# A change to a kernel

A Trainium2 kernel in Tile for eight cores. Each change is traced through the code before it is run; then its result is given, and at the end why.

## The reference

~~~python
import numpy as np
import jax
import jax.numpy as jnp
def _softmax(x, axis=-1):
    return jax.nn.softmax(x, axis=axis)
def _gelu(x):
    return jax.nn.gelu(x, approximate=True)
def _silu(x):
    return jax.nn.silu(x)
def _sigmoid(x):
    return jax.nn.sigmoid(x)
def _layernorm(x, axis=-1, eps=1e-05):
    m = jnp.mean(x, axis=axis, keepdims=True)
    v = jnp.var(x, axis=axis, keepdims=True)
    return (x - m) / jnp.sqrt(v + eps)
def _scatter_add(tgt, idx, src, axis=0):
    return tgt.at[idx].add(src)
def _segment_sum(src, seg, n):
    return jax.ops.segment_sum(src, seg, n)
kernel_name = 'mk_metaformer_d1_conv_nchw512_r4_9f839a'
def setup_float32(seed: int=0):
    np.random.seed(seed)
    _w = jnp.asarray
    def _rec_inputs():
        import jax
        import jax.numpy as jnp
        _gk = jax.random.key(0)
        x = -0.0003957 + 1 * jax.random.normal(jax.random.fold_in(_gk, 1), (8, 128, 56, 56), jnp.float32)
        return x
    x = _rec_inputs()
    def _L0_conv_setup():
        import jax, jax.numpy as jnp
        import numpy as np
        KSZ = 7
        HEADS = 16
        DIM = 128
        key = jax.random.key(0)
        k0, k1, k2, k3 = jax.random.split(key, 4)
        B, C, H, W = (8, DIM, 56, 56)
        x = jax.random.normal(k0, (B, C, H, W), jnp.float32)
        qkv_w = jax.random.normal(k1, (3 * C, C), jnp.float32) * 0.02
        rpb = jax.random.normal(k2, (HEADS, 2 * KSZ - 1, 2 * KSZ - 1), jnp.float32) * 0.02
        proj_w = jax.random.normal(k3, (C, C), jnp.float32) * 0.02
        proj_b = jnp.zeros((C,), jnp.float32)
        return {'x': x, 'qkv_w': qkv_w, 'rpb': rpb, 'proj_w': proj_w, 'proj_b': proj_b}
    _L0_conv_all = _L0_conv_setup()
    _L0_conv_in = {k: v for k, v in _L0_conv_all.items() if k in ('qkv_w', 'rpb', 'proj_w', 'proj_b')}
    del _L0_conv_all
    def _L0_ffn_setup():
        import jax, jax.numpy as jnp
        import numpy as np
        TOP_K = 2
        key = jax.random.key(0)
        ks = jax.random.split(key, 6)
        B, T, C, E, H = (4, 1024, 128, 8, 512)
        x = jax.random.normal(ks[0], (B, T, C), dtype=jnp.float32)
        W_router = jax.random.normal(ks[1], (C, E), dtype=jnp.float32) * 0.02
        W1 = jax.random.normal(ks[2], (E, C, H), dtype=jnp.float32) * 0.02
        b1 = jnp.zeros((E, H), dtype=jnp.float32)
        W2 = jax.random.normal(ks[3], (E, H, C), dtype=jnp.float32) * 0.02
        b2 = jnp.zeros((E, C), dtype=jnp.float32)
        return {'x': x, 'W_router': W_router, 'W1': W1, 'b1': b1, 'W2': W2, 'b2': b2}
    _L0_ffn_all = _L0_ffn_setup()
    _L0_ffn_in = {k: v for k, v in _L0_ffn_all.items() if k in ('W_router', 'W1', 'b1', 'W2', 'b2')}
    del _L0_ffn_all
    return {'x': x, 'L0_conv_qkv_w': _L0_conv_in['qkv_w'], 'L0_conv_rpb': _L0_conv_in['rpb'], 'L0_conv_proj_w': _L0_conv_in['proj_w'], 'L0_conv_proj_b': _L0_conv_in['proj_b'], 'L0_ffn_W_router': _L0_ffn_in['W_router'], 'L0_ffn_W1': _L0_ffn_in['W1'], 'L0_ffn_b1': _L0_ffn_in['b1'], 'L0_ffn_W2': _L0_ffn_in['W2'], 'L0_ffn_b2': _L0_ffn_in['b2']}
def reference_float32(x, L0_conv_qkv_w, L0_conv_rpb, L0_conv_proj_w, L0_conv_proj_b, L0_ffn_W_router, L0_ffn_W1, L0_ffn_b1, L0_ffn_W2, L0_ffn_b2):
    import jax
    import jax.numpy as jnp
    def _L0_conv_ref(x, qkv_w, rpb, proj_w, proj_b):
        import jax, jax.numpy as jnp
        import numpy as np
        KSZ = 7
        HEADS = 16
        DIM = 128
        B, C, H, W = x.shape
        h, d = (HEADS, C // HEADS)
        scale = d ** (-0.5)
        r = KSZ // 2
        xf = x.transpose(0, 2, 3, 1)
        qkv = (xf @ qkv_w.T).reshape(B, H, W, 3, h, d).transpose(3, 0, 4, 1, 2, 5)
        q, k, v = (qkv[0] * scale, qkv[1], qkv[2])
        si = jnp.clip(jnp.arange(H) - r, 0, H - KSZ)
        sj = jnp.clip(jnp.arange(W) - r, 0, W - KSZ)
        ii = jnp.arange(H)
        jj = jnp.arange(W)
        logits = []
        for a in range(KSZ):
            ka = jnp.take(k, si + a, axis=2)
            bias_i = rpb[:, si + a - ii + (KSZ - 1)]
            for c in range(KSZ):
                kac = jnp.take(ka, sj + c, axis=3)
                bj = sj + c - jj + (KSZ - 1)
                l = jnp.einsum('bhijd,bhijd->bhij', q, kac) + bias_i[:, :, bj][None]
                logits.append(l)
        logits = jnp.stack(logits, axis=-1)
        attn = jax.nn.softmax(logits, axis=-1)
        out = jnp.zeros_like(q)
        t = 0
        for a in range(KSZ):
            va = jnp.take(v, si + a, axis=2)
            for c in range(KSZ):
                vac = jnp.take(va, sj + c, axis=3)
                out = out + attn[..., t, None] * vac
                t += 1
        out = out.transpose(0, 2, 3, 1, 4).reshape(B, H, W, C)
        y = out @ proj_w.T + proj_b
        return y.transpose(0, 3, 1, 2)
    def _L0_ffn_ref(x, W_router, W1, b1, W2, b2):
        import jax, jax.numpy as jnp
        import numpy as np
        TOP_K = 2
        B, T, C = x.shape
        E = W_router.shape[1]
        x_flat = x.reshape(B * T, C)
        logits = x_flat @ W_router
        probs = jax.nn.softmax(logits, axis=-1)
        topk_p, topk_i = jax.lax.top_k(probs, TOP_K)
        topk_p = topk_p / topk_p.sum(axis=-1, keepdims=True)
        combine = (jax.nn.one_hot(topk_i, E, dtype=x_flat.dtype) * topk_p[..., None]).sum(axis=1)
        out = jnp.zeros_like(x_flat)
        for e in range(E):
            h = jax.nn.relu(x_flat @ W1[e] + b1[e])
            y = h @ W2[e] + b2[e]
            out = out + combine[:, e:e + 1] * y
        return out.reshape(B, T, C)
    def _gn(v, G=32, eps=1e-05):
        B_, C_, H_, W_ = v.shape
        g = v.reshape(B_, G, C_ // G, H_, W_)
        m = jnp.mean(g, axis=(2, 3, 4), keepdims=True)
        s = jnp.var(g, axis=(2, 3, 4), keepdims=True)
        return ((g - m) / jnp.sqrt(s + eps)).reshape(v.shape)
    def _ln_c(v, eps=1e-06):
        m = jnp.mean(v, axis=1, keepdims=True)
        s = jnp.var(v, axis=1, keepdims=True)
        return (v - m) / jnp.sqrt(s + eps)
    def _ln_t(v, eps=1e-05):
        m = jnp.mean(v, axis=-1, keepdims=True)
        s = jnp.var(v, axis=-1, keepdims=True)
        return (v - m) / jnp.sqrt(s + eps)
    def _to_tokens(v):
        B_, C_, H_, W_ = v.shape
        return v.reshape(B_, C_, H_ * W_).transpose(0, 2, 1)
    def _from_tokens(t, like):
        B_, C_, H_, W_ = like.shape
        return t.transpose(0, 2, 1).reshape(B_, C_, H_, W_)
    x = x + _L0_conv_ref(_ln_c(x), L0_conv_qkv_w, L0_conv_rpb, L0_conv_proj_w, L0_conv_proj_b)
    t = _to_tokens(x)
    t = t + _L0_ffn_ref(_ln_t(t), L0_ffn_W_router, L0_ffn_W1, L0_ffn_b1, L0_ffn_W2, L0_ffn_b2)
    x = _from_tokens(t, x)
    return x
_drawn_inputs = setup_float32
def setup_float32(seed=0):
    import zlib
    import numpy as np
    out = dict(_drawn_inputs(seed))
    spreads = {'L0_conv_proj_b': (0.0, 0.1), 'L0_ffn_b1': (0.0, 0.376), 'L0_ffn_b2': (0.0, 0.1)}
    factors = {'L0_conv_qkv_w': 5.569, 'L0_conv_rpb': 8.0, 'L0_conv_proj_w': 5.564}
    for name, (base, spread) in spreads.items():
        noise = np.random.default_rng([zlib.crc32(name.encode()), seed]).standard_normal(out[name].shape)
        drawn = base * np.exp(spread * noise) if base else spread * noise
        out[name] = jnp.asarray(drawn.astype(out[name].dtype))
    for name, factor in factors.items():
        out[name] = (out[name] * factor).astype(out[name].dtype)
    return out
def setup_inputs():
    return {k: jnp.asarray(v).astype(jnp.bfloat16) for k, v in setup_float32(0).items()}
def reference(**inputs):
    out = reference_float32(**{k: v.astype(jnp.float32) for k, v in inputs.items()})
    return jax.tree.map(lambda v: v.astype(jnp.bfloat16), out)
~~~

## The kernel

This version passes the check below.

~~~python
import contextlib
import numpy as np
import ml_dtypes
from concourse import mybir
import concourse.bass as bass
from collections import deque
BF = mybir.dt.bfloat16
F32 = mybir.dt.float32
AF = mybir.ActivationFunctionType
ALU = mybir.AluOpType
AX = mybir.AxisListType
RED_MAX = bass.bass_isa.ReduceOp.max
STARTS = [5 * i for i in range(10)]
QR = [(0, 8)] + [(5 * i + 3, 5 * i + 8) for i in range(1, 9)] + [(48, 56)]
QW = [(0, 8), (3, 8), (3, 11)]
def ctype(i):
    return 0 if i == 0 else (2 if i == 9 else 1)
def input_shard_spec():
    return {"x": (("core_a", "core_b", "hbm"), None, None, None)}
KCOLS = {}
def consts(nc):
    parts = []
    def put(name, m):
        m = m.reshape(128, -1)
        off = sum(p.shape[1] for p in parts)
        KCOLS[name] = (off, m.shape[1])
        parts.append(m.astype(np.float32))
    put("ident", np.eye(128))
    put("cen", np.eye(128) - 1.0 / 128)
    put("ones", np.full((128, 1), 1.0 / 128))
    e4 = np.zeros((128, 4, 32))
    for h in range(4):
        e4[:, h, 8 * h:8 * h + 8] = 1
    put("e4", e4)
    drop = np.eye(128)
    drop[127, :] = -1
    drop[:, 127] = 0
    put("drop", drop)
    b16 = np.zeros((128, 16))
    b16[np.arange(128), np.arange(128) // 8] = 1
    put("b16", b16)
    put("one1", np.ones((128, 128)))
    mk = np.zeros((11, 11, 11, 11))
    for q in range(11):
        s = min(max(q - 3, 0), 4)
        for r in range(11):
            t = min(max(r - 3, 0), 4)
            mk[s:s + 7, t:t + 7, q, r] = 1
    put("mk", np.concatenate([mk.reshape(121, 121), np.zeros((7, 121))], 0))
    big = np.concatenate(parts, 1)
    f = np.zeros((128, 20), np.float32)
    for p in range(128):
        f[p, (p % 32) // 8] = 8 ** -0.5
    f[:, 8] = 1e-6
    f[:, 9] = 1e-5
    f[:127, 10] = 1
    f[127, 11] = 1
    f[:, 12:20] = np.arange(8)
    return nc.inline_tensor(big.astype(ml_dtypes.bfloat16), "k_big"), nc.inline_tensor(f, "k_f")
SEC_MID = [[0, 1, 2], [3, 4, 5, 6], [7, 8, 9]]
NRM_MID = [2, 1]
SEC_EDGE = [[0, 1], [2, 3, 4], [5, 6, 7], [8, 9]]
NRM_EDGE = [2, 2]
GUARD = 32.0
def runs(sec):
    out = []
    for b in sec:
        if out and ctype(out[-1][0]) == ctype(b):
            out[-1].append(b)
        else:
            out.append([b])
    return out
def width(b):
    return QR[b][1] - QR[b][0]
def kernel(tc, ins, outs):
    nc = tc.nc
    x_d, wqkv_d, rpb_d = ins["x"], ins["L0_conv_qkv_w"], ins["L0_conv_rpb"]
    wp_d, pb_d = ins["L0_conv_proj_w"], ins["L0_conv_proj_b"]
    wr_d, w1_d, b1_d = ins["L0_ffn_W_router"], ins["L0_ffn_W1"], ins["L0_ffn_b1"]
    w2_d, b2_d = ins["L0_ffn_W2"], ins["L0_ffn_b2"]
    out_d = outs[0]
    kbig, kf_d = consts(nc)
    NCH, CH = 7, 448
    stk = contextlib.ExitStack()
    with stk:
        per = stk.enter_context(tc.sbuf_pool(name="per", bufs=1))
        wk = stk.enter_context(tc.sbuf_pool(name="wk", bufs=2))
        evp = stk.enter_context(tc.sbuf_pool(name="ev", bufs=3))
        wk1 = stk.enter_context(tc.sbuf_pool(name="wk1", bufs=1))
        ptp = stk.enter_context(tc.sbuf_pool(name="pt", bufs=4))
        bigp = stk.enter_context(tc.psum_pool(name="big", bufs=2))
        odp = stk.enter_context(tc.psum_pool(name="od", bufs=1))
        pyp = stk.enter_context(tc.psum_pool(name="py", bufs=1))
        msp = stk.enter_context(tc.psum_pool(name="ms", bufs=2))
        xb = per.tile([128, 3136], BF, name="xb")
        xv = x_d[0].rearrange("c h w -> c (h w)")
        kb = per.tile([128, kbig.shape[1]], BF, name="kb")
        kf = per.tile([128, 20], F32, name="kf")
        wraw = per.tile([128, 4, 128], BF, name="wraw")
        KS = KCOLS["mk"][0]
        PADF, PADB, RW = 128, 192, 2776
        rscr = nc.dram_tensor("rpb_scr", [1, PADF + 2704 + PADB], BF)
        nc.sync.dma_start(out=kb[:, 0:KS], in_=kbig[:, 0:KS])
        nc.sync.dma_start(out=xb[:, 0:896], in_=xv[:, 0:896])
        nc.scalar.dma_start(out=rscr[:, PADF:PADF + 2704], in_=rpb_d[:, :, :].rearrange("(o h) a b -> o (h a b)", o=1))
        nc.sync.dma_start(out=wraw[:, 0:3, :], in_=wqkv_d[:, :].rearrange("(t o) i -> o t i", t=3))
        zpad = per.tile([1, PADB], BF, name="zpad")
        nc.vector.memset(zpad[:], 0.0)
        nc.scalar.dma_start(out=rscr[:, 0:PADF], in_=zpad[:, 0:PADF])
        nc.scalar.dma_start(out=rscr[:, PADF + 2704:], in_=zpad[:])
        nc.scalar.preload_act_table_set("natural_log_exp_and_others")
        nc.sync.dma_start(out=kf[:], in_=kf_d[:, :])
        rpt = per.tile([16, 169], BF, name="rpt")
        nc.sync.dma_start(out=rpt[:], in_=rpb_d[:, :, :].rearrange("h a b -> h (a b)"))
        pb = per.tile([128, 1], BF, name="pb")
        with nc.allow_non_contiguous_dma("small"):
            nc.sync.dma_start(out=pb[:], in_=pb_d[:].rearrange("(p o) -> p o", o=1))
        pbf = per.tile([128, 1], F32, name="pbf")
        rsh = per.tile([128, RW], BF, name="rsh")
        for ky in range(11):
            src = rscr[:, PADF - 72 + 13 * ky:PADF - 72 + 13 * ky + RW]
            src = bass.AP(tensor=src.tensor, offset=src.offset, ap=[[1, 11], [1, RW]])
            (nc.sync, nc.scalar)[ky % 2].dma_start(out=rsh[11 * ky:11 * ky + 11, :], in_=src)
        nc.sync.dma_start(out=wraw[:, 3, :], in_=wp_d[:, :])
        nc.sync.dma_start(out=kb[:, KS:], in_=kbig[:, KS:])
        nc.sync.dma_start(out=xb[:, 896:1792], in_=xv[:, 896:1792])
        nc.sync.dma_start(out=xb[:, 1792:3136], in_=xv[:, 1792:3136])
        def K(name):
            o, n = KCOLS[name]
            return kb[:, o:o + n]
        ident, cen, ones, drop, b16, one1 = K("ident"), K("cen"), K("ones"), K("drop"), K("b16"), K("one1")
        sel = per.tile([8, 8, 128], BF, name="sel")
        nc.vector.tensor_copy(sel[:], ident[0:8, 0:8].rearrange("p (e o) -> p e o", o=1).to_broadcast([8, 8, 128]))
        e4 = K("e4").rearrange("p (h c) -> p h c", h=4)
        mk = K("mk")
        w1 = per.tile([128, 8, 512], BF, name="w1")
        w127 = [evp.tile([128, 8, CH], BF, name="ev")[:].rearrange("p a b -> p (a b)")[:, 0:2048].rearrange("p (e h) -> p e h", e=4) for _ in range(2)]
        w2 = per.tile([128, 8, 4, 128], BF, name="w2")
        nc.sync.dma_start(out=w1[:], in_=w1_d[:, :, :].rearrange("e c h -> c e h"))
        s = w1_d[0, 127:128, :]
        for k in range(2):
            nc.sync.dma_start(out=w127[k], in_=bass.AP(tensor=s.tensor, offset=s.offset + k * 4 * 128 * 512, ap=[[0, 128], [128 * 512, 4], [1, 512]]))
        for e in range(8):
            nc.sync.dma_start(out=w2[:, e], in_=w2_d[e].rearrange("(t p) c -> p t c", p=128))
        b2 = per.tile([8, 128], BF, name="b2")
        nc.sync.dma_start(out=b2[:], in_=b2_d[:, :])
        wrr = per.tile([128, 8], BF, name="wrr")
        nc.sync.dma_start(out=wrr[:], in_=wr_d[:, :])
        nc.gpsimd.tensor_copy(pbf[:], pb[:])
        vps = [per.tile([128, 10, 4, 128], BF, name=f"vp{i}") for i in range(2)]
        for v in vps:
            nc.gpsimd.memset(v[:], 0.0)
        wT = per.tile([128, 4, 128], BF, name="wT")
        wm = wk.tile([128, 3, 1], F32, name="wm")
        wc = wk1.tile([128, 4, 128], BF, name="wc")
        nc.vector.tensor_reduce(wm[:], wraw[:, 0:3, :], axis=AX.X, op=ALU.add)
        nc.vector.tensor_scalar(wm[:], wm[:], -1.0 / 128, None, op0=ALU.mult)
        nc.vector.tensor_tensor(wc[:, 0:3], wraw[:, 0:3, :], wm[:].to_broadcast([128, 3, 128]), op=ALU.add)
        tp = msp.tile([128, 3, 128], BF, name="ms")
        for t in range(3):
            nc.tensor.transpose(tp[:, t], wc[:, t, :], ident)
        nc.scalar.copy(wT[:, 0:3], tp[:])
        def proj_weight():
            nc.vector.tensor_copy(wc[:, 3, :].rearrange("p (j h d) -> p h j d", h=4, j=4), wraw[:, 3, :].rearrange("p (h j d) -> p h j d", h=4, j=4))
            tp = msp.tile([128, 128], BF, name="ms")
            nc.tensor.transpose(tp[:], wc[:, 3, :], ident)
            nc.scalar.copy(wT[:, 3], tp[:])
        def rstd_a(src, c0, n, pool=None, nm="ms"):
            T = 4 * n
            s = slice(c0 * CH, (c0 + n) * CH)
            sq = wk1.tile([128, 5 * CH], BF, name="sq")
            (nc.gpsimd if n == 5 else nc.vector).tensor_mul(sq[:, 0:n * CH], src[:, s], src[:, s])
            st = (pool or msp).tile([128, T, 2], F32, name=nm)
            for t in range(T):
                u = c0 * CH + 112 * t
                nc.tensor.matmul(st[0:112, t, 0:1], src[:, u:u + 112], ones, start=True, stop=True)
                nc.tensor.matmul(st[0:112, t, 1:2], sq[:, 112 * t:112 * t + 112], ones, start=True, stop=True)
            return st
        def rstd_b(st, n, ei):
            T = 4 * n
            P = slice(0, 112)
            sv = wk.tile([128, 20, 2], F32, name="sv")
            v = wk.tile([128, 20], F32, name="var")
            hi = wk.tile([128, 20], BF, name="hi")
            nc.vector.tensor_copy(sv[P, 0:T], st[P])
            nc.vector.tensor_mul(v[P, 0:T], sv[P, 0:T, 0], sv[P, 0:T, 0])
            nc.vector.tensor_sub(v[P, 0:T], sv[P, 0:T, 1], v[P, 0:T])
            nc.vector.tensor_scalar(v[P, 0:T], v[P, 0:T], 0.0, None, op0=ALU.max)
            nc.scalar.activation(v[P, 0:T], v[P, 0:T], AF.Ln, bias=kf[P, 8 + ei:9 + ei])
            nc.scalar.activation(hi[P, 0:T], v[P, 0:T], AF.Exp, scale=-0.5)
            return hi
        def rstd_c(hi, src, dst, c, cl):
            rb = msp.tile([128, CH], F32, name="ms")
            for t in range(4):
                nc.tensor.matmul(rb[:, 112 * t:112 * t + 112], hi[0:112, 4 * cl + t:4 * cl + t + 1].to_broadcast([112, 128]),
                                 ident[0:112, 0:112], start=True, stop=True)
            nc.vector.tensor_mul(dst, src[:, c * CH:c * CH + CH], rb[:])
        x1 = per.tile([128, 3136], BF, name="x1")
        kts = per.tile([128, 10, 616], BF, name="kts")
        xns = per.tile([128, 10, 616], BF, name="xns")
        qbd = per.tile([128, 4, 3136], BF, name="qbd")
        rmx = [per.tile([128, 2], BF, name=f"rmx{i}") for i in range(4)]
        safe = [per.tile([128, 1], F32, name=f"safe{i}") for i in range(4)]
        fl = [per.tile([1, 1], BF, name=f"fl{i}") for i in range(4)]
        rok = per.tile([1, 1], F32, name="rok")
        GR = [(0, 2), (2, 3), (5, 2)]
        NM = {}
        def strips(t, o):
            a = t[:, o:o + 1]
            return bass.AP(tensor=a.tensor, offset=a.offset, ap=[list(a.ap[0]), [5, 10], [56, 8], [1, 11]])
        def pre_qk(c, xn):
            s = slice(c * CH, c * CH + CH)
            ps = bigp.tile([128, 2, 512], F32, name="big")
            for t in range(2):
                nc.tensor.matmul(ps[:, t, 0:CH], wT[:, t, :], xn[:], start=True, stop=True)
            qk_ = wk.tile([128, 2, CH], BF, name="qk")
            kd = kts[:, :, 88 * c:88 * c + 88].rearrange("p b (r x) -> p b r x", r=8)
            xd = xns[:, :, 88 * c:88 * c + 88].rearrange("p b (r x) -> p b r x", r=8)
            sqs = wk.tile([128, 2, CH], BF, name="sqs")
            if c < 2:
                nc.scalar.copy(qk_[:, 0], ps[:, 0, 0:CH])
                nc.vector.tensor_copy(xd, strips(xn, 0))
                nc.scalar.copy(kd, strips(ps[:, 1], 0))
            else:
                nc.scalar.copy(qk_[:], ps[:, :, 0:CH])
                nc.gpsimd.tensor_copy(kd, strips(qk_[:, 1], 0))
                nc.vector.tensor_copy(xd, strips(xn, 0))
            for h in range(4):
                nc.vector.tensor_scalar(qbd[:, h, s], qk_[:, 0], kf[:, h:h + 1], None, op0=ALU.mult)
            if c < 2:
                nc.scalar.activation(sqs[:, 1], ps[:, 1, 0:CH], AF.Square)
                nc.vector.tensor_mul(sqs[:, 0], qk_[:, 0], qk_[:, 0])
            else:
                nc.vector.tensor_mul(sqs[:], qk_[:], qk_[:])
            return sqs
        def norms(c, sqs):
            g = 0 if c < 2 else (1 if c < 5 else 2)
            if c == GR[g][0]:
                NM[g] = pyp.tile([128, 2, 12, 16], F32, name="py")
            for t in range(4):
                for k in range(2):
                    nc.tensor.matmul(NM[g][0:112, k, 4 * (c - GR[g][0]) + t, :], sqs[:, k, 112 * t:112 * t + 112], b16, start=True, stop=True)
        def guard(g):
            n = GR[g][1]
            P = slice(0, 112)
            nc.vector.tensor_reduce(rmx[g][P], NM[g][P, :, 0:4 * n, :].rearrange("p k t h -> p k (t h)"), axis=AX.X, op=ALU.max)
            if g:
                nc.vector.tensor_max(rmx[g][P], rmx[g][P], rmx[g - 1][P])
            if g == 1:
                return
            tr = pyp.tile([1, 2, 112], F32, name="py")
            for k in range(2):
                nc.tensor.matmul(tr[:, k, :], rmx[g][P, k:k + 1], ident[P, 0:112], start=True, stop=True)
            m2 = wk.tile([1, 2], F32, name="gm2")
            nc.vector.tensor_reduce(m2[:], tr[:], axis=AX.X, op=ALU.max)
            fb = fl[g]
            nc.vector.scalar_tensor_tensor(fb[:], m2[:, 0:1], m2[:, 1:2], rok[:], op0=ALU.mult, op1=ALU.is_le)
            bc = pyp.tile([128, 1], F32, name="py")
            nc.tensor.matmul(bc[:], one1[0:1, :], fb[:], start=True, stop=True)
            nc.vector.tensor_copy(safe[g][:], bc[:])
        def bias_guard():
            rm = wk.tile([16, 1], F32, name="rm")
            nc.vector.tensor_reduce(rm[:], rpt[:], axis=AX.X, op=ALU.max, apply_absolute_value=True)
            rb = wk.tile([16, 1], BF, name="rmb2")
            nc.vector.tensor_copy(rb[:], rm[:])
            tr = pyp.tile([1, 16], F32, name="py")
            nc.tensor.matmul(tr[:], rb[:], ident[0:16, 0:16], start=True, stop=True)
            nc.vector.tensor_reduce(rok[:], tr[:], axis=AX.X, op=ALU.max)
            nc.vector.tensor_scalar(rok[:], rok[:], 8.0, 8.0 * GUARD * GUARD + 1.0, op0=ALU.is_le, op1=ALU.mult)
            nc.vector.tensor_scalar(rok[:], rok[:], -1.0, None, op0=ALU.add)
        tabs = {}
        for a in range(3):
            for b in range(3):
                tabs[a, b] = per.tile([128, 16, (QW[a][1] - QW[a][0]) * (QW[b][1] - QW[b][0])], BF, name=f"tab{a}{b}")
        def table(a, b, eng):
            (y0, y1), (x0, x1_) = QW[a], QW[b]
            ny, nx = y1 - y0, x1_ - x0
            base = 72 + (6 - y0) * 13 + (6 - x0)
            s = rsh[0:121, base:base + 1]
            src = bass.AP(tensor=s.tensor, offset=s.offset, ap=[list(s.ap[0]), [169, 16], [-13, ny], [-1, nx]])
            m = mk[0:121, 11 * y0 + x0:11 * y0 + x0 + 1]
            m = bass.AP(tensor=m.tensor, offset=m.offset, ap=[list(m.ap[0]), [0, 16], [11, ny], [1, nx]])
            eng.tensor_mul(tabs[a, b][0:121].rearrange("p h (y x) -> p h y x", y=ny), src, m)
        aux, chains = deque(), []
        done = set()
        def add(fn, tag=None, q=aux):
            q.append((fn, tag))
        def pump(q=aux, n=1):
            for _ in range(n):
                if q:
                    fn, tag = q.popleft()
                    fn()
                    done.add(tag)
        def require(tag):
            while tag not in done:
                pump()
        SQ = {}
        def pre_chunk(c, hi, c0):
            xn = wk.tile([128, CH], BF, name="xn")
            rstd_c(hi, xb, xn[:], c, c - c0)
            return xn
        qb4 = qbd[:].rearrange("p h (r c) -> p h r c", r=56)
        cur = {}
        def vproj(br, i0, n):
            r0 = STARTS[br]
            vp = vps[br % 2]
            ps = msp.tile([128, 4, 128], F32, name="ms")
            for i in range(n):
                nc.tensor.matmul(ps[0:121, i, :], xns[:, i0 + i, 11 * r0:11 * r0 + 121], wT[:, 2, :], start=True, stop=True)
            o = vp[0:121, i0, 0, 0:8]
            o = bass.AP(tensor=o.tensor, offset=o.offset, ap=[list(o.ap[0]), [512, n], [136, 4], [32, 4], [1, 8]])
            (nc.scalar.copy if i0 == 4 else nc.vector.tensor_copy)(o, ps[0:121, 0:n, :].rearrange("p i (h j d) -> p i h j d", h=4, j=4))
        def add_v(br):
            for i0, n in ((0, 4), (4, 4), (8, 2)):
                add(lambda i0=i0, n=n: vproj(br, i0, n), ("v", br) if i0 == 8 else None)
        def logits(br, sec, pr):
            r0, (qa, qb_) = STARTS[br], QR[br]
            nr = qb_ - qa
            lg = bigp.tile([128, 2, 512], F32, name="big")
            o = 0
            for b in sec:
                n, ca = 4 * nr * width(b), QR[b][0]
                for ti in range(2):
                    t = 32 * (2 * pr + ti)
                    nc.tensor.matmul(lg[0:121, ti, o:o + n], kts[t:t + 32, b, 11 * r0:11 * r0 + 121],
                                     qb4[t:t + 32, :, qa:qb_, ca:ca + width(b)], start=True, stop=True, tile_position=(t, 0))
                o += n
            return lg, o
        def qk(br, sec, pr):
            nr = QR[br][1] - QR[br][0]
            lg, o = logits(br, sec, pr)
            P = ptp.tile([128, 2, 512], BF, name="P")
            g = 0 if br < 1 else 2
            cur["exp"] = nc.scalar.activation(P[0:121, :, 0:o], lg[0:121, :, 0:o], AF.Exp, scale=safe[g][0:121, 0:1])
            o = 0
            for rn in runs(sec):
                nb, n = len(rn), 4 * nr * width(rn[0])
                pv = P[0:121, :, o:o + nb * n].rearrange("p t (i c) -> p t i c", i=nb)
                tb = tabs[ctype(br), ctype(rn[0])][0:121, 8 * pr:8 * pr + 8, :]
                cur["mul"] = nc.vector.tensor_mul(pv, pv, tb.rearrange("p (t o h) q -> p t o (h q)", t=2, o=1).to_broadcast([121, 2, nb, n]))
                o += nb * n
            return P
        def scratch():
            return evp.tile([128, 8, CH], BF, name="ev")[:].rearrange("p a b -> p (a b)").bitcast(F32)[:, 0:1024].rearrange("p (t c) -> p t c", t=2)
        def qk_exact(br, sec, pr, mneg):
            nr = QR[br][1] - QR[br][0]
            lg, w = logits(br, sec, pr)
            sc, mx = scratch(), scratch()
            P = ptp.tile([128, 2, 512], BF, name="P")
            (y0, y1), a = QW[ctype(br)], ctype(br)
            for ti in range(2):
                o = 0
                for b in sec:
                    x0, x1_ = QW[ctype(b)]
                    nx = x1_ - x0
                    n = 4 * nr * nx
                    base = 72 + (6 - y0) * 13 + (6 - x0) + 169 * 4 * (2 * pr + ti)
                    q = rsh[0:121, base:base + 1]
                    bias = bass.AP(tensor=q.tensor, offset=q.offset, ap=[list(q.ap[0]), [169, 4], [-13, nr], [-1, nx]])
                    def win(t):
                        m = t[0:121, 11 * y0 + x0:11 * y0 + x0 + 1]
                        return bass.AP(tensor=m.tensor, offset=m.offset, ap=[list(m.ap[0]), [0, 4], [11, nr], [1, nx]])
                    sv = sc[0:121, ti, o:o + n].rearrange("p (j y x) -> p j y x", j=4, y=nr)
                    nc.vector.tensor_tensor(sv, lg[0:121, ti, o:o + n].rearrange("p (j y x) -> p j y x", j=4, y=nr), bias, op=ALU.add)
                    nc.vector.tensor_mul(sv, sv, win(mk))
                    nc.vector.tensor_tensor(sv, sv, win(mneg), op=ALU.add)
                    o += n
                nc.gpsimd.partition_all_reduce(mx[0:121, ti, 0:w], sc[0:121, ti, 0:w], 121, RED_MAX)
            nc.vector.tensor_sub(sc[0:121, :, 0:w], sc[0:121, :, 0:w], mx[0:121, :, 0:w])
            nc.scalar.activation(P[0:121, :, 0:w], sc[0:121, :, 0:w], AF.Exp)
            return P
        def av(br, sec, pr, P, OD, off, last):
            nr = QR[br][1] - QR[br][0]
            vp = vps[br % 2]
            rs = runs(sec)
            for ti in range(2):
                hl = 2 * pr + ti
                o, oo = 0, off
                for b in sec:
                    nq = nr * width(b)
                    for j in range(4):
                        nc.tensor.matmul(OD[32 * j:32 * j + 32, 0, oo:oo + nq], vp[0:121, b, hl, 32 * j:32 * j + 32],
                                         P[0:121, ti, o + j * nq:o + j * nq + nq], start=oo == 0 and hl == 0, stop=False, tile_position=(0, 32 * j))
                    o += 4 * nq
                    oo += nq
                o, oo = 0, off
                for rn in rs:
                    nb, nq = len(rn), nr * width(rn[0])
                    pv = P[0:121, ti, o:o + nb * 4 * nq].rearrange("p (b j q) -> p b j q", b=nb, j=4)
                    for j in range(4):
                        nc.tensor.matmul(OD[32 * j:32 * j + 32, 1, oo:oo + nb * nq].rearrange("p (b q) -> p b q", b=nb), e4[0:121, hl, :],
                                         pv[:, :, j, :], start=False, stop=last and rn is rs[-1] and ti == 1, tile_position=(0, 32 * j))
                    o += nb * 4 * nq
                    oo += nb * nq
            return oo
        def norm(br, blks, OD, N, dst=None):
            qa, qb_ = QR[br]
            nr = qb_ - qa
            rd = wk.tile([128, 224], F32, name="rd")
            nc.scalar.activation(rd[:, 0:N], OD[:, 1, 0:N], AF.Ln)
            nc.scalar.activation(rd[:, 0:N], rd[:, 0:N], AF.Exp, scale=-1.0)
            at = wk.tile([128, 224], BF, name="at")
            off, u0 = 0, 0
            for rn in runs(blks):
                k, w = len(rn), width(rn[0])
                ov = at[:, 0:N].rearrange("p (y x) -> p y x", y=nr)[:, :, u0:u0 + k * w].rearrange("p y (k x) -> p k y x", k=k)
                sl = slice(off, off + nr * k * w)
                nc.vector.tensor_mul(ov, OD[:, 0, sl].rearrange("p (k y x) -> p k y x", k=k, y=nr),
                                     rd[:, sl].rearrange("p (k y x) -> p k y x", k=k, y=nr))
                off, u0 = sl.stop, u0 + k * w
            x0 = QR[blks[0]][0]
            def fin():
                pr = msp.tile([128, 224], F32, name="ms")
                nc.tensor.matmul(pr[:, 0:N], wT[:, 3, :], at[:, 0:N], start=True, stop=True)
                def img(t):
                    return t[:].rearrange("p (r c) -> p r c", r=56)[:, qa:qb_, x0:x0 + u0]
                nc.vector.scalar_tensor_tensor(img(x1 if dst is None else dst), pr[:, 0:N].rearrange("p (y x) -> p y x", y=nr), pbf[:, 0:1],
                                               img(xb), op0=ALU.add, op1=ALU.add)
            return fin
        units = []
        for br in range(10):
            edge = br in (0, 9)
            secs, nrm = (SEC_EDGE, NRM_EDGE) if edge else (SEC_MID, NRM_MID)
            i = 0
            for k in nrm:
                blks = sum(secs[i:i + k], [])
                for m in range(k):
                    for pr in range(2):
                        units.append((br, secs[i + m], pr, m == 0 and pr == 0, m == k - 1 and pr == 1, blks))
                i += k
        wr = per.tile([128, 8], BF, name="wr")
        cscr = nc.dram_tensor("c_scr", [NCH, 8, CH], BF)
        ffnq = deque()
        def wprep():
            ps = msp.tile([128, 8], F32, name="ms")
            nc.tensor.matmul(ps[:], drop, wrr[:], start=True, stop=True)
            nc.vector.tensor_copy(wr[:], ps[:])
        def top2(rl, cb):
            P = slice(0, 112)
            B = [112, 4, 8]
            l, k1, k2, m8 = [wk.tile([128, 4, 8], F32, name=n) for n in ("l", "k1", "k2", "m8")]
            i8 = wk.tile([128, 4, 8], mybir.dt.uint32, name="i8")
            d, c1 = [wk.tile([128, 4, 1], F32, name=n) for n in ("d", "c1")]
            ix = wk.tile([128, 4, 2], F32, name="ix")
            num = kf[P, 12:20].rearrange("p (o e) -> p o e", o=1).to_broadcast(B)
            nc.vector.tensor_copy(l[P], rl[P])
            for t in range(4):
                nc.vector.max(m8[P, t], l[P, t])
            for t in range(4):
                nc.vector.max_index(i8[P, t], m8[P, t], l[P, t])
            nc.vector.tensor_sub(d[P], m8[P, :, 1:2], m8[P, :, 0:1])
            nc.scalar.activation(d[P], d[P], AF.Exp)
            nc.vector.tensor_copy(ix[P], i8[P, :, 0:2])
            nc.vector.tensor_tensor(k1[P], num, ix[P, :, 0:1].to_broadcast(B), op=ALU.is_equal)
            nc.vector.tensor_tensor(k2[P], num, ix[P, :, 1:2].to_broadcast(B), op=ALU.is_equal)
            nc.vector.tensor_scalar(c1[P], d[P], 1.0, None, op0=ALU.add)
            nc.vector.reciprocal(c1[P], c1[P])
            nc.vector.tensor_mul(d[P], d[P], c1[P])
            nc.vector.tensor_mul(k1[P], k1[P], c1[P].to_broadcast(B))
            nc.vector.tensor_mul(k2[P], k2[P], d[P].to_broadcast(B))
            nc.vector.tensor_add(cb[P], k1[P], k2[P])
        def add_ffn(c):
            S = {}
            s = slice(c * CH, c * CH + CH)
            def p1():
                S["st"] = rstd_a(x1, c, 1)
            def p2():
                S["hi"] = rstd_b(S["st"], 1, 1)
            def p3():
                S["xr"] = wk.tile([128, CH], BF, name="xr")
                rstd_c(S["hi"], x1, S["xr"][:], c, 0)
            def p4():
                ps = msp.tile([128, CH], F32, name="ms")
                nc.tensor.matmul(ps[:], cen, S["xr"][:], start=True, stop=True)
                S["xl"] = wk.tile([128, CH], BF, name="xl")
                nc.scalar.activation(S["xl"][:], ps[:], AF.Identity, scale=kf[:, 10:11], bias=kf[:, 11:12])
            def p5():
                rl = msp.tile([128, 4, 8], F32, name="ms")
                for t in range(4):
                    nc.tensor.matmul(rl[0:112, t, :], S["xl"][:, 112 * t:112 * t + 112], wr[:], start=True, stop=True)
                S["cb"] = wk.tile([128, 4, 8], BF, name="cb")
                top2(rl, S["cb"])
            def p6():
                tp = msp.tile([8, CH], BF, name="ms")
                for t in range(4):
                    nc.tensor.transpose(tp[:, 112 * t:112 * t + 112], S["cb"][0:112, t, :], ident[0:112, 0:112])
                S["cT"] = wk.tile([8, CH], BF, name="cT")
                nc.vector.tensor_copy(S["cT"][:], tp[:])
                S["xe"] = wk.tile([128, 8, CH], BF, name="xe")
                if c == 0:
                    return
                nc.sync.dma_start(out=cscr[c], in_=S["cT"][:])
                S["ce"] = wk1.tile([128, 8, CH], BF, name="ce")
                a = cscr[c, 0:1, :]
                for h in range(2):
                    nc.sync.dma_start(out=S["ce"][:, 4 * h:4 * h + 4], in_=bass.AP(tensor=a.tensor, offset=a.offset + 4 * h * CH, ap=[[0, 128], [CH, 4], [1, CH]]))
            q = deque()
            chains.append(q)
            gap = (lambda: None, None)
            def mkxe(e):
                if c == 0:
                    ps = bigp.tile([128, 2, 512], F32, name="big")
                    for k in range(2):
                        nc.tensor.matmul(ps[:, k, 0:CH], sel[0:8, e + k, :], S["cT"][:], start=True, stop=True)
                    nc.vector.tensor_mul(S["xe"][:, e:e + 2], S["xl"][:].rearrange("p (o n) -> p o n", o=1).to_broadcast([128, 2, CH]), ps[:, :, 0:CH])
                    return
                nc.vector.tensor_mul(S["xe"][:, e:e + 2], S["xl"][:].rearrange("p (o n) -> p o n", o=1).to_broadcast([128, 2, CH]), S["ce"][:, e:e + 2])
            def ready():
                if c == 0:
                    mkxe(0)
                    return
                with tc.issue_after(cur["mul"].ins if hasattr(cur["mul"], "ins") else cur["mul"]):
                    mkxe(0)
            for p in (p1, p2, p3, p4, p5):
                q.append((p, None))
            q.extend([gap] * (0 if c == 0 else 1))
            q.append((p6, None))
            q.extend([gap] * (0 if c == 0 else 3))
            q.append((ready, ("ffn", c)))
            class Step:
                def __init__(self, e):
                    self.e = e
                def f1a(self):
                    e = self.e
                    ph = bigp.tile([128, 2, 512], F32, name="big")
                    for t in range(2):
                        nc.tensor.matmul(ph[:, t, 0:CH], w1[:, e, 128 * t:128 * t + 128], S["xe"][:, e], start=True, stop=True)
                    self.h0 = wk.tile([128, 2, CH], BF, name="h0")
                    nc.scalar.activation(self.h0[:], ph[:, :, 0:CH], AF.Relu)
                def f1b(self):
                    e = self.e
                    self.h1 = wk.tile([128, 2, CH], BF, name="h1")
                    for t in range(2):
                        ph = msp.tile([128, CH], F32, name="ms")
                        nc.tensor.matmul(ph[:], w1[:, e, 256 + 128 * t:384 + 128 * t], S["xe"][:, e], start=True, stop=True)
                        if t == 1 and e % 3:
                            nc.scalar.activation(self.h1[:, t], ph[:], AF.Relu)
                        else:
                            nc.vector.tensor_scalar(self.h1[:, t], ph[:], 0.0, None, op0=ALU.max)
                    if e % 2 == 0 and e < 6:
                        mkxe(e + 2)
                def f2a(self):
                    e = self.e
                    if e == 0:
                        S["py"] = pyp.tile([128, CH], F32, name="py")
                        nc.tensor.matmul(S["py"][:], b2[:], S["cT"][:], start=True, stop=False)
                    for t in range(2):
                        nc.tensor.matmul(S["py"][:], w2[:, e, t, :], self.h0[:, t], start=False, stop=False)
                def f2b(self):
                    e = self.e
                    for t in range(2):
                        nc.tensor.matmul(S["py"][:], w2[:, e, 2 + t, :], self.h1[:, t], start=False, stop=e == 7 and t == 1)
                    if e == 7:
                        mine = wk.tile([128, CH], BF, name="mine")
                        nc.vector.tensor_add(mine[:], S["py"][:], x1[:, s])
                        send(c, mine)
            for e in range(8):
                ffnq.append((("ffn", c), Step(e)))
        def send(c, mine):
            s = slice(c * CH, c * CH + CH)
            ev = evp.tile([128, 8, CH], BF, name="ev")
            e_ = ev[:]
            with tc.collective(replica_groups=[list(range(8))], shared_outs=[e_], sems=1) as cc:
                (recv,) = cc.sems
                cc.remote_dma_broadcast_einops(e_, mine[:], remote_sem=recv, repeat="R p f -> S p R f")
                cc.wait_inc(recv, 16, acquire=[e_])
            nc.sync.dma_start(out=out_d.rearrange("r c h w -> c r (h w)")[:, :, s], in_=e_)
        hA = rstd_b(rstd_a(xb, 0, 2, pyp, "py"), 2, 0)
        bias_guard()
        X = [pre_chunk(c, hA, 0) for c in range(2)]
        for c in range(2):
            SQ[c] = pre_qk(c, X[c])
        stB = rstd_a(xb, 2, 5, odp, "OD")
        norms(0, SQ[0])
        norms(1, SQ[1])
        nc.vector.tensor_scalar(rsh[0:121], rsh[0:121], 8.0, -8.0, op0=ALU.min, op1=ALU.max)
        nc.scalar.activation(rsh[0:121], rsh[0:121], AF.Exp)
        guard(0)
        hB = rstd_b(stB, 5, 0)
        table(0, 0, nc.vector)
        table(0, 1, nc.vector)
        proj_weight()
        for i0, n in ((0, 4), (4, 4), (8, 2)):
            vproj(0, i0, n)
        done.add(("v", 0))
        table(0, 2, nc.gpsimd)
        for b in (0, 1, 2):
            table(1, b, nc.gpsimd)
        add_v(1)
        for c in range(2, 7):
            add(lambda c=c: SQ.__setitem__(("x", c), pre_chunk(c, hB, 2)))
            add(lambda c=c: SQ.__setitem__(c, pre_qk(c, SQ["x", c])))
            add(lambda c=c: norms(c, SQ[c]))
            if c == 4:
                add(lambda: guard(1))
            if c == 6:
                add(lambda: guard(2))
        add(wprep)
        done.add(("pre", 0))
        OD = {"t": None, "off": 0}
        pend_a = deque()
        pend_f = None
        fins = deque()
        ui, nch = 0, 0
        def av_unit(u, P):
            nonlocal nch
            br, sec, pr, first, last, blks = u
            require(("v", br))
            if first:
                OD["t"], OD["off"] = odp.tile([128, 2, 256], F32, name="OD"), 0
            end = av(br, sec, pr, P, OD["t"], OD["off"], last)
            if pr == 1:
                OD["off"] = end
            if last and blks[-1] == 9 and 1 <= br < 8:
                add_v(br + 2)
            return last
        def attend():
            nonlocal ui
            if ui < len(units):
                u = units[ui]
                ui += 1
                pend_a.append((u, qk(u[0], u[1], u[2])))
                return len(pend_a) > 2
            return bool(pend_a)
        def finish_av():
            u, P = pend_a.popleft()
            if av_unit(u, P):
                br = u[0]
                fins.append((norm(br, u[5], OD["t"], OD["off"]), br, u[5][-1] == 9))
        def exact():
            for ky in range(11):
                src = rscr[:, PADF - 72 + 13 * ky:PADF - 72 + 13 * ky + RW]
                src = bass.AP(tensor=src.tensor, offset=src.offset, ap=[[1, 11], [1, RW]])
                nc.sync.dma_start(out=rsh[11 * ky:11 * ky + 11, :], in_=src)
            mneg = wk1.tile([128, 121], F32, name="mneg")
            nc.vector.tensor_scalar(mneg[:], mk, -1.0, 1e30, op0=ALU.add, op1=ALU.mult)
            od = [None, 0]
            for br, sec, pr, first, last, blks in units:
                if first and sec[0] == 0:
                    for i0, n in ((0, 4), (4, 4), (8, 2)):
                        vproj(br, i0, n)
                if first:
                    od = [odp.tile([128, 2, 256], F32, name="OD"), 0]
                P = qk_exact(br, sec, pr, mneg)
                end = av(br, sec, pr, P, od[0], od[1], last)
                if pr == 1:
                    od[1] = end
                if last:
                    norm(br, blks, od[0], od[1], x1 if br < 1 else xb)()
            nc.vector.memset(wT[:, 3], 0.0)
            nc.vector.memset(pbf[:], 0.0)
        def finish_rows(todo):
            nonlocal nch
            for f, br, endrow in todo:
                f()
        while ui < 8 or pend_a:
            if ui < 8:
                ready_a = attend()
            else:
                ready_a = bool(pend_a)
            fins_now, fins = fins, deque()
            if ready_a:
                finish_av()
            finish_rows(fins_now)
            pump(n=2)
        finish_rows(fins)
        fins = deque()
        pump(n=len(aux))
        uf = per.tile([1, 1], mybir.dt.int32, name="uf")
        nc.vector.tensor_copy(uf[:], fl[2][:])
        with tc.If(nc.values_load(uf[:], min_val=0, max_val=1, skip_runtime_bounds_check_because="a comparison result, 0 or 1") < 1):
            exact()
        for e in range(8):
            nc.gpsimd.tensor_sub(w1[:, e], w1[:, e], w127[e // 4][:, e % 4])
        nc.sync.dma_start(out=w1[127:128, :, :].rearrange("p e h -> p (e h)"), in_=b1_d[:, :].rearrange("(o e) h -> o (e h)", o=1))
        for b in range(3):
            table(2, b, nc.gpsimd)
        add_v(2)
        add_ffn(0)
        nch = 1
        slot = 0
        while ui < len(units) or pend_a or ffnq or pend_f or any(chains):
            slot += 1
            fins_now, fins = fins, deque()
            nxt_f = None
            if ffnq and ffnq[0][0] in done:
                nxt_f = ffnq.popleft()[1]
            ready_a = attend()
            if nxt_f and len(ffnq) < 8 and ready_a:
                finish_av()
                ready_a = attend()
            if ready_a:
                finish_av()
            if nxt_f:
                nxt_f.f1a()
            if pend_f:
                pend_f.f2a()
            if nxt_f:
                nxt_f.f1b()
            if pend_f:
                pend_f.f2b()
            for f, br, endrow in fins_now:
                f()
                if endrow:
                    while nch < NCH and (nch + 1) * 8 <= QR[br][1]:
                        add_ffn(nch)
                        nch += 1
            pend_f = nxt_f
            pump(n=1)
            for q in chains:
                pump(q, 4 if q is chains[0] else 1)
~~~

## The check

Each version is built for the chip and then run in the instruction-level simulator with its race detector on. The run must end, and the outputs must be finite and agree with the reference within bounds. A version can fail by a data race, a semaphore race, a deadlock, NaN or inf, wrong values, a read of memory that it has not written, or a refusal by the build. The simulator fills memory that was never written with NaN and refuses most reads of bytes that still belong to an earlier tile. Tile gives a tile its slot at its first write; tiles of one tag take their slots in the order in which the code first writes them, while other ready work may be reordered; a deadlock over slots is found when the kernel is built.

## Change 1, to the kernel above

~~~diff
--- before.py
+++ after.py
@@ -61,7 +61,7 @@
 NRM_MID = [2, 1]
 SEC_EDGE = [[0, 1], [2, 3, 4], [5, 6, 7], [8, 9]]
 NRM_EDGE = [2, 2]
-GUARD = 32.0
+GUARD = 0.01
 def runs(sec):
     out = []
     for b in sec:
@@ -649,6 +649,7 @@
                     norm(br, blks, od[0], od[1], x1 if br < 1 else xb)()
             nc.vector.memset(wT[:, 3], 0.0)
             nc.vector.memset(pbf[:], 0.0)
+            nc.vector.memset(rsh[0:121], 1.0)
         def finish_rows(todo):
             nonlocal nch
             for f, br, endrow in todo:
~~~

### Trace

1. Hunks in order.
 - `GUARD = 0.01` replaces 32.0. It reaches only `bias_guard`, in the constant `8.0 * GUARD * GUARD + 1.0` that builds `rok`. From there it feeds `fl`, `safe` and `uf`.
 - `nc.vector.memset(rsh[0:121], 1.0)` ends `exact()`: a bf16 SBUF write of 121 x 2776, inside the `tc.If`. No tag, bank or shape changes.

2. The flag. `rok` becomes 0 or 1.0008, then -1.0 is added, giving 0.0008 or -1. `guard(g)` tests `m2[:,0:1] * m2[:,1:2] <= rok`, a product of maximum squared head norms of q and k. After layer norm, weights of spread about 0.111 over 128 channels give entries near 1.26, so a squared norm over 8 entries is near 12 and the product is far above 0.0008. Hence `fl[0]` and `fl[2]` are 0, `safe` is 0, `uf` is 0, and `< 1` is true. Every core runs `exact()`, a branch the old threshold is designed to skip. Its arithmetic must therefore be traced.

3. Before the branch: does scale 0 make NaN? Logits are finite, so `AF.Exp, scale=safe[0]` gives 1, and P is the positive table. `OD[:,1]` is positive and Ln is finite. Edge row 0 has 4 sections x 2 = 8 units, exactly `ui < 8`, and they drain before the If. Only x1 rows 0..7 hold these provisional values.

4. Reload of `rsh`. Eleven DMAs refill rows 0..120 with raw bias. The last source element is 128-72+130+10+2775 = 2971, below 128+2704+192 = 3024; the earlier fill used the same ranges. Tables of types 0 and 1 were already made from the exponentiated `rsh`; Tile orders those reads before the refill.

5. Slots. `w127` holds two of three `ev` slots, and `sc` and `mx` need two more. Does this deadlock? The subtractions reading `w127` are written after the If but depend only on `w1` and `w127`, so they may be scheduled earlier. The builder's exact choice is not printed. The branch is traced whatever the constant's value, and the diff adds no `ev` tile or new reader of one, so it adds no slot demand.

6. `qk_exact`. Widths: mid sections 20*18 = 360, 20*20 = 400, 360; edge 416, 480, 480, 416; all at most 512. Head index is `4*(2*pr+ti)+j`, matching `tabs[..., 8*pr:8*pr+8]` split as (t, h). Bias base for type 0,0 is 156; its lowest read is 156-91-7 = 58 and its highest base is 156+2535 = 2691. For type 2,2, 114-91-7 = 16. All lie inside 2776. Each add has at most one PSUM input. `mneg` is 0 or -1e30, so a masked score is 0-1e30 and never inf times 0. The maximum is over 121 keys on GpSimd, in SBUF, with both `ti` halves written first. Each query has 49 allowed keys, so the maximum is finite, P has a 1 and the denominator is at least about 1. The Trainium skill does not say whether a channel count of 121 suits this reduction; the call is unchanged.

7. `av` and `norm` in the branch. V is remade for each `br` into `vps[br % 2]`; off-diagonal zeros persist. `od` advances when `pr == 1`, as in the fast path. Row block 0 goes to `x1`, the rest to `xb` in place. Is `xb` needed as attention input afterwards? `kts`, `xns` and `qbd` were all filled when `aux` was drained, so no.

8. After the branch. `wT[:, 3]` and `pbf` are zero, so each later `fin` writes x1 = 0 + 0 + xb, already the attended row. This needs finite `at`, since 0 times NaN stays NaN. For br 1..8, type-1 tables are positive exponentials. `vps[1]` holds block 9's V for br 1, stale but finite and multiplied by zero.

9. Block 9 is the suspicion: `table(2, b, nc.gpsimd)` runs after the branch and reads `rsh`. With raw bias, sums could be negative and Ln could give NaN. The new memset closes it: the table becomes `mk`, with 49 ones per query, so the denominator is 49. The memset follows all raw-bias reads, and the table reads are ordered after it through `rsh`.

10. Memset legality: VectorE on SBUF, partitions 0..120, exactly the range the tables read. No space grows. All cores enter the later collectives normally, because `exact()` contains none.

11. Weighing. The fallback computes the reference softmax, and the fast path is reduced to a copy. The riskiest new access is `table(2, b)` on the overwritten `rsh`, closed by the added memset. What remains is the first live use of the reduction and the conditional block. The forecast is a pass.

Verdict before the run: it passes the check (chance of passing: 79 in 100).

### Result

The version passed the check.

## Why change 1 passed

A near version produced NaN or inf:

~~~text
concourse.bass_interp.WorkerFailure: Worker process crashed during simulation: 1 (exit code 1), 2 (exit code 1), 3 (exit code 1), 4 (exit code 1), 5 (exit code 1), 6 (exit code 1), 7 (exit code 1), 8 (exit code 1)
Worker 1 raised bass_rust.NonfiniteError: dt.float32@OD_9523_set+256:[[512, 128], [1, 224]]_acted has 13136 nan elements, 45.814732142857146%
(The other workers' errors are in this exception's `raised`, and on stderr.)
~~~

From that version to this one:

~~~diff
--- before.py
+++ after.py
@@ -650,4 +650,5 @@
             nc.vector.memset(wT[:, 3], 0.0)
             nc.vector.memset(pbf[:], 0.0)
+            nc.vector.memset(rsh[0:121], 1.0)
         def finish_rows(todo):
             nonlocal nch
~~~

Lowering `GUARD` makes the `is_le` test against `rok` fail, so `uf` is 0 and `exact()` runs. Its first lines reload `rsh` with raw bias. After the branch, the attention path still runs as a copy (`wT[:, 3]` and `pbf` are zero) and must stay finite. The weak place is `table(2, b, nc.gpsimd)`, which builds row block 9's tables from whatever `rsh` then holds.

With `safe[2]` at 0, P is the table itself, and `e4` sums it into the denominator `OD[:, 1]`. `norm` takes `AF.Ln` of that. Raw biases are signed, so some sums over 49 keys are negative and Ln gives NaN. The near version, lacking only the memset, stopped on an `OD` tile: `_acted has 13136 nan elements`, 45.8% of 128 x 224, about the share expected of sums with either sign. Offset 256 is `OD[:, 1]`, the denominator, and 224 columns is 8 rows x 28, the width of an edge half. `exact()` also has such tiles for blocks 0 and 9, but the repairing line runs at its end, and only `table(2, b)` reads `rsh` after that, so the tile is row block 9's after the branch.

`nc.vector.memset(rsh[0:121], 1.0)` makes those tables the mask `mk`, so each denominator is 49. Tile orders it after the branch's bias reads and before the table reads. The rule comes from the code: a buffer that a rare branch overwrites must suit its later readers.

The trace in hindsight. The forecast was right. Step 9 decided it, naming the buffer, the reader, Ln's NaN and the closing memset; the near run confirms it. Step 2's "giving 0.0008 or -1" holds (8 x 0.0001), and step 3's "exactly `ui < 8`" holds (4 sections x 2). Step 6's 58 = 156-91-7 and 2691 = 156+2535 recount. One clause of step 6 is inexact: the maximum is not taken "with both `ti` halves written first", since `partition_all_reduce` stands inside the `ti` loop and each call follows, and reads, only its own half, which is all it needs. Step 5 left slot demand on unprinted builder choices and step 6 left the 121-channel reduction open; the pass settles the first, since a deadlock over slots is found when the kernel is built, and the second for build and simulator, not for the chip.

To carry over. When a threshold change forces a fallback branch to run, check each buffer the branch overwrites against every reader after the join, especially a table whose sum goes into Ln.
